# A change to a kernel

A Trainium2 kernel in Tile. Each change is traced through the code before it is run; then its result is given, and at the end why.

## The inputs

From the reference program:

~~~python
kernel_name = 'mk_conv_preact_d4_conv_nchw128_4a3cc7'
~~~

The reference program's inputs, by name, type and shape:

~~~text
x: float32 [8, 128, 64, 64]
L0_conv_conv_w: float32 [64, 64, 3, 3]
L0_conv_conv_b: float32 [64]
L0_conv_expand_w: float32 [64, 128]
L0_conv_concat_w: float32 [128, 64]
L0_conv_concat_b: float32 [64]
L0_conv_ln_g: float32 [64]
L0_conv_ln_b: float32 [64]
L0_conv_in_w: float32 [64, 256]
L0_conv_in_b: float32 [256]
L0_conv_conv1d_w: float32 [3, 128]
L0_conv_conv1d_b: float32 [128]
L0_conv_xproj_w: float32 [128, 36]
L0_conv_dt_w: float32 [4, 128]
L0_conv_dt_b: float32 [128]
L0_conv_A_log: float32 [128, 16]
L0_conv_D_ssm: float32 [128]
L0_conv_out_w: float32 [128, 64]
L0_conv_out_b: float32 [64]
L1_conv_w_down: float32 [128, 128, 9]
L1_conv_w_up: float32 [128, 128, 9]
L1_conv_w_right: float32 [128, 128, 9]
L1_conv_w_left: float32 [128, 128, 9]
L2_conv_w1: float32 [128, 128, 5, 1]
L2_conv_w3: float32 [128, 1, 3, 1]
L2_conv_w4: float32 [128, 3, 1, 8]
L3_conv_offset_w: float32 [27, 128, 3, 3]
L3_conv_offset_b: float32 [27]
L3_conv_dcn_w: float32 [128, 128, 3, 3]
L3_conv_dcn_b: float32 [128]
L3_conv_gamma: float32 [128]
L3_conv_beta: float32 [128]
~~~

## The kernel

This version passes the check below. Parts that the changes do not touch are left out, as marked.

~~~python
from contextlib import ExitStack
import numpy as np
import concourse.bass as bass
import concourse.tile as tile
from concourse import mybir
from concourse._compat import with_exitstack
from concourse.masks import make_identity
F32 = mybir.dt.float32
I32 = mybir.dt.int32
AF = mybir.ActivationFunctionType
ALU = mybir.AluOpType
PSUM = bass.MemoryType.PSUM
DRAM = bass.MemoryType.DRAM
P = 128
B, C, H, W = 8, 128, 64, 64
HW = H * W
NB2 = B // 2
GC, D, DI, N, R, KC = 64, 64, 128, 16, 4, 3
T = 512
TR = T // W
NCH = HW // T
KK = 9
SIDE = H + 3
NT = HW // P
@with_exitstack
def conv_preact_kernel(ctx: ExitStack, tc: tile.TileContext, a: dict, out: bass.AP):
    nc = tc.nc
    x_in = a["x"].rearrange("b c h w -> b c (h w)")
    y_out = out.rearrange("b c h w -> b c (h w)")
    const = ctx.enter_context(tc.tile_pool(name="const", bufs=1))
    dram = ctx.enter_context(tc.tile_pool(name="dram", bufs=1, space=DRAM))
    ident = const.tile([P, P], F32, name="ident")
    make_identity(nc, ident)
    gmat = const.tile([P, P], F32, name="gmat")
    nc.gpsimd.memset(gmat, 0.25)
# ... lines 36 to 44 left out
    eps = const.tile([P, 1], F32, name="eps")
    nc.gpsimd.memset(eps, 1e-5)
    x1d = [dram.tile([C, HW], F32, name=f"x1d{b}") for b in range(B)]
    x2d = [dram.tile([C, HW], F32, name=f"x2d{b}") for b in range(B)]
    od = [dram.tile([C, HW], F32, name=f"od{b}") for b in range(B)]
    x3d = [dram.tile([C, HW], F32, name=f"x3d{b}") for b in range(B)]
    tables = [dram.tile([SIDE * SIDE, 4 * C], F32, name=f"table{b}") for b in range(B)]
    norm1 = const.tile([P, B, 2], F32, name="norm1")
    layer0(tc, a, ident, gmat, x_in, x1d, norm1)
    norm2 = {}
    with tc.tile_pool(name="x", bufs=1) as xp, tc.tile_pool(name="l1", bufs=2) as w2, tc.tile_pool(
        name="l1ps", bufs=4, space=PSUM
    ) as pp, tc.manual_schedule():
        X = [xp.tile([P, HW, NB2], F32, name=f"X{i}") for i in range(2)]
        for i in range(2):
            run(load_x(tc, w2, x1d, norm1, X[i], i))
        run(propagate(tc, a, w2, pp, X))
        for b in range(B):
            st = w2.tile([P, NCH, 6], F32, name="st2")
            run(residual(tc, w2, x1d, x2d, X[b // NB2], b, st))
            norm2[b] = group_norm(tc, w2, pp, gmat, eps, st, "ps_gn")
            keep = const.tile([P, 2], F32, name=f"norm2_{b}")
            for i in range(2):
                nc.vector.tensor_copy(keep[:, i : i + 1], norm2[b][i])
            norm2[b] = keep[:, 0:1], keep[:, 1:2]
    st = const.tile([P, B * NCH, 6], F32, name="bn_st")
    with tc.tile_pool(name="l2w", bufs=1) as wp, tc.tile_pool(name="l2", bufs=2) as w2, tc.tile_pool(
        name="l3", bufs=2) as w3, tc.tile_pool(name="l2ps", bufs=1, space=PSUM) as p2, tc.tile_pool(
        name="l3ps", bufs=2, space=PSUM
    ) as p3, tc.tile_pool(name="l3pr", bufs=1, space=PSUM) as pr, tc.manual_schedule():
        two = Layer2(tc, a, ident, gmat, eps, x2d, x3d, tables, norm2, wp, w2, p2)
        three = Layer3(tc, a, ident, tables, od, st, wp, w3, p3, pr)
        plans = {}
        for b in range(B):
            for when, what in two.plan(b).items():
                plans.setdefault(b * two.TICKS + when, []).extend(what)
        for n in range(min(plans), (B + 1) * two.TICKS):
            b, i = n // two.TICKS - 1, n % two.TICKS
            if b >= 0:
                three.tick(b, i, two.done[b])
            for f in plans.pop(n, ()):
                f()
        while three.late:
            three.tick()
    finish(tc, a, eps, od, x3d, y_out, st, const)
def layer0(tc, a, ident, gmat, x_in, x1d, norm1):
    nc = tc.nc
    CH = 2 * T
    CR = CH // W
    NCK = HW // CH
    with ExitStack() as ctx:
        wp = ctx.enter_context(tc.tile_pool(name="l0w", bufs=1))
        w2 = ctx.enter_context(tc.tile_pool(name="l0", bufs=2))
        pu = ctx.enter_context(tc.tile_pool(name="l0u", bufs=2, space=PSUM))
        pdt = ctx.enter_context(tc.tile_pool(name="l0dt", bufs=1, space=PSUM))
        py = ctx.enter_context(tc.tile_pool(name="l0y", bufs=1, space=PSUM))
        pg = ctx.enter_context(tc.tile_pool(name="l0g", bufs=1, space=PSUM))
        def load(name, shape, *parts):
            t = wp.tile(shape, F32, name=name)
            for sl, src in parts:
                nc.sync.dma_start(t[sl], src)
            return t
        ALL, LO, HI = slice(0, P), slice(0, 64), slice(64, P)
        both = lambda src: ((LO, src), (HI, src))
# ... lines 109 to 111 left out
        xproj_w = load("xproj_w", [DI, R + 2 * N], (ALL, a["xproj_w"]))
        xdt_t = load("xdt_t", [R, DI], (slice(0, R), a["xdt_t"]))
        dt_w = load("dt_w", [R, DI], (slice(0, R), a["dt_w"]))
        concat_b = load("concat_b", [P, 1], *both(a["concat_b"]))
        ln_g = load("ln_g", [P, 1], *both(a["ln_g"]))
        ln_b = load("ln_b", [P, 1], *both(a["ln_b"]))
        in_b = load("in_b", [DI, 2], (ALL, a["in_b"]))
        c1_w = load("c1_w", [DI, KC], (ALL, a["conv1d_w"]))
        c1_rows = load("c1_rows", [P, KC * DI], (ALL, a["conv1d_rows"].to_broadcast([P, KC * DI])))
        c1_b = load("c1_b", [DI, 1], (ALL, a["conv1d_b"]))
        dt_b = load("dt_b", [DI, 1], (ALL, a["dt_b"]))
# ... lines 123 to 128 left out
        with tc.manual_schedule():
            nc.scalar.preload_act_table_set("exp_and_others")
            nc.vector.tensor_add(out_b, out_b, concat_b)
            eps = wp.tile([P, 1], F32, name="eps0")
            nc.gpsimd.memset(eps, 1e-5)
            def ps_g(name):
                return pg.tile([P, T], F32, tag="g", name=name)
            avg = wp.tile([P, P], F32, name="avg")
# ... lines 137 to 139 left out
            ps = ps_g("ps_ec")
            nc.tensor.matmul(ps[LO, 0:D], lhsT=expand_t, rhs=concat_w, start=True, stop=True)
            ec = wp.tile([D, D], F32, name="ec")
            nc.vector.tensor_copy(ec, ps[LO, 0:D])
            row = wp.tile([D, 1], F32, name="row")
            nc.vector.reduce_sum(row, ec, axis=mybir.AxisListType.X)
            nc.vector.tensor_scalar_mul(row, row, -1.0 / D)
            ecc = wp.tile([D, D], F32, name="ecc")
# ... lines 148 to 150 left out
            cbc = wp.tile([P, 1], F32, name="cbc")
# ... lines 152 to 159 left out
            w_k = wp.tile([P, KC, DI], F32, name="w_k")
# ... lines 161 to 163 left out
            b_xc = wp.tile([DI, KC], F32, name="b_xc")
# ... lines 165 to 170 left out
            w_dt = wp.tile([DI, DI], F32, name="w_dt")
            nc.vector.tensor_copy(w_dt, ps[:, 0:DI])
            w_bc = wp.tile([DI, 2, 8, N], F32, name="w_bc")
# ... lines 174 to 179 left out
            quad = wp.tile([P, 32], F32, name="quad")
# ... lines 181 to 183 left out
            m_u = wp.tile([P, 4, 8, N], F32, name="m_u")
# ... lines 185 to 187 left out
            m_dt = wp.tile([P, 4, 8, N], F32, name="m_dt")
# ... lines 189 to 191 left out
            m_y = wp.tile([P, 4, 32], F32, name="m_y")
# ... lines 193 to 201 left out
            def norm_product(mv, gm, name):
# ... lines 203 to 205 left out
                dm = w2.tile([P, 3], F32, name=f"{name}_dm")
# ... lines 207 to 216 left out
            S = {}
            events = {}
            variances = []
            def logs(halves):
                for e, ln in halves:
                    nc.scalar.activation(ln, e, AF.Ln, bias=1.0)
                for v, _ in variances:
                    nc.scalar.activation(v, v, AF.Ln, bias=eps)
                nc.scalar.preload_act_table_set("exp_and_others")
                for v, rs in variances:
                    nc.scalar.activation(rs, v, AF.Exp, scale=-0.5)
                variances.clear()
            def at(when, what):
                events.setdefault(when, []).append(what)
            def plan_stats(b, t0):
                st = w2.tile([P, 8, 6], F32, name="st0")
                def part(i):
                    xs = w2.tile([P, T], F32, name="x_st")
                    nc.sync.dma_start(xs, x_in[b][:, i * T : (i + 1) * T])
                    at_next = lambda: nc.vector.bn_stats(st[:, i, :], xs)
                    return at_next
                def done():
                    mv = w2.tile([P, 2], F32, name="mv0")
                    nc.vector.bn_aggr(mv, st.rearrange("p a s -> p (a s)"))
                    gm = w2.tile([P, 1], F32, name="gm0")
                    rs = w2.tile([P, 1], F32, name="rs0")
                    variances.append((norm_product(mv, gm, "n0"), rs))
                    norm0[b] = gm, rs
# ... lines 245 to 249 left out
            def plan_chunk(c):
# ... lines 251 to 257 left out
                def load_x():
                    s["xr"] = w2.tile([P, CR + 2, W], F32, name="xr", bufs=4)
                    nc.sync.dma_start(
                        s["xr"][:, first : first + n_rows, :], x_in[b].rearrange("p (r w) -> p r w", w=W)[:, lo:hi, :]
                    )
                def normalize():
                    gm, rs = norm0[b]
                    s["xn"] = w2.tile([P, CR + 2, W], F32, name="xn", bufs=4)
                    sl = slice(first, first + n_rows)
                    nc.vector.tensor_scalar(s["xn"][:, sl, :], s["xr"][:, sl, :], gm, rs, ALU.subtract, ALU.mult)
                def half_x(h, rows=LO):
                    return s["xn"][rows, 1 + 8 * h : 9 + 8 * h, :].rearrange("p r w -> p (r w)")
                def t_product():
                    ps = ps_g("ps_t")
                    for h, sl in enumerate((LO, HI)):
                        nc.tensor.matmul(ps[sl, :], lhsT=ecc, rhs=half_x(h), start=True, stop=True)
                    s["tc"] = w2.tile([P, T], F32, name="tcen")
                    s["sq"] = w2.tile([P, T], F32, name="sq")
                    nc.scalar.activation(s["sq"], ps, AF.Square, bias=cbc)
                    nc.scalar.activation(s["tc"], ps, AF.Identity, bias=cbc)
                def t_var():
                    ps = ps_g("ps_var")
                    nc.tensor.matmul(ps, lhsT=avg, rhs=s["sq"], start=True, stop=True)
                    nc.scalar.copy(s["sq"], ps)
                    variances.append((s["sq"], s["sq"]))
                def t_norm():
                    q = s["q"] = w2.tile([P, KC - 1 + T], F32, name="q")
                    if g == 0:
                        nc.gpsimd.memset(q[LO, 0 : KC - 1], 0.0)
                    nc.gpsimd.tensor_mul(q[:, KC - 1 :], s["tc"], s["sq"])
                def t_edge():
                    q = s["q"]
                    if g:
                        nc.scalar.copy(q[LO, 0 : KC - 1], S[c - 1]["q"][HI, T:])
                    nc.scalar.copy(q[HI, 0 : KC - 1], q[LO, T:])
                def xs_product(h):
                    q, sl = s["q"], (LO, HI)[h]
                    if h == 0:
                        s["xz"] = w2.tile([DI, 4, T], F32, name="xz", bufs=1)
# ... lines 297 to 306 left out
                def z_product(h):
                    q, sl = s["q"], (LO, HI)[h]
                    ps = ps_g("ps_z")
                    nc.tensor.matmul(ps, lhsT=in_w[sl, DI:], rhs=q[sl, KC - 1 :], start=True, stop=True)
                    nc.scalar.activation(s["xz"][:, 2 + h], ps, AF.Identity, bias=in_b[:, 1:2])
                def silu():
                    act = w2.tile([DI, 4, T], F32, name="act", bufs=3)
                    nc.scalar.activation(act, s["xz"], AF.Silu)
                    nc.scalar.preload_act_table_set("exp_and_others")
                    s["xc"], s["zs"] = act[:, 0:2], act[:, 2:4]
                def v_product(h):
                    if h == 0:
                        s["e"] = w2.tile([DI, 2, T], F32, name="e", bufs=1)
                        s["rv"] = w2.tile([DI, 2, T], F32, name="rv", bufs=1)
                    ps = ps_g("ps_v")
                    nc.tensor.matmul(ps, lhsT=w_dt, rhs=s["xc"][:, h], start=True, stop=True)
                    nc.scalar.activation(s["e"][:, h], ps, AF.Abs, bias=dt_b)
                    nc.scalar.activation(s["rv"][:, h], ps, AF.Relu, bias=dt_b)
                def v_exp():
                    nc.scalar.activation(s["e"], s["e"], AF.Exp, scale=-1.0)
                def v_log():
                    s["ln"] = w2.tile([DI, 2, T], F32, name="ln", bufs=1)
                    logs([(s["e"], s["ln"])])
                def v_round():
                    s["w"] = w2.tile([DI, 2, T], F32, name="w", bufs=1)
                    nc.vector.tensor_scalar(s["w"], s["e"], 1.0, 1.0, ALU.add, ALU.subtract)
                def v_sum(h):
                    if h == 0:
                        s["dt"] = w2.tile([DI, 2, T], F32, name="dt")
                        s["u"] = w2.tile([DI, 2, T], F32, name="u")
                    w, dt = s["w"][:, h], s["dt"][:, h]
                    nc.gpsimd.tensor_sub(w, s["e"][:, h], w)
                    nc.gpsimd.tensor_add(w, w, s["ln"][:, h])
                    nc.gpsimd.tensor_add(dt, w, s["rv"][:, h])
                    nc.gpsimd.tensor_mul(s["u"][:, h], dt, s["xc"][:, h])
                def bc_product(i, h):
                    if i == 0:
                        s["bc", h] = w2.tile([P, 2, T], F32, name="bc", bufs=3)
                    ps = ps_g("ps_bc")
                    nc.tensor.matmul(
                        ps, lhsT=w_bc[:, i].rearrange("p d n -> p (d n)"), rhs=s["xc"][:, h], start=True, stop=True
                    )
                    nc.scalar.copy(s["bc", h][:, i], ps)
                def y_gate(h):
                    y = s["y", h] = w2.tile([DI, T], F32, name="y", bufs=3)
                    nc.vector.scalar_tensor_tensor(y, s["xc"][:, h], d_ssm, s["ps_y", h], ALU.mult, ALU.add)
                def y_mul(h):
                    y = s["y", h]
                    nc.gpsimd.tensor_mul(y, y, s["zs"][:, h])
                taps = [4] + [k for k in range(9) if k != 4]
                def conv_taps(ks):
                    if 4 in ks:
                        s["ps_c"] = ps_g("ps_c")
                        s["res"] = w2.tile([P, 2, T], F32, name="res")
# ... lines 361 to 377 left out
                def y_product():
                    ps = ps_g("ps_o")
                    for h, sl in enumerate((LO, HI)):
                        nc.tensor.matmul(ps[sl], lhsT=ec, rhs=half_x(h), start=True, stop=False)
                    for h, sl in enumerate((LO, HI)):
                        nc.tensor.matmul(ps[sl], lhsT=out_w, rhs=s["y", h], start=False, stop=True)
                    for h, sl in enumerate((LO, HI)):
                        nc.scalar.activation(s["res"][LO, h], ps[sl], AF.Relu, bias=out_b[sl])
                def out_add():
                    res = s["res"]
                    xr = s["xr"][:, 1 : 1 + CR, :].rearrange("p r w -> p (r w)")
                    res = res.rearrange("p h t -> p (h t)")
                    nc.gpsimd.tensor_add(res, res, xr)
                    nc.sync.dma_start(x1d[b][:, g * CH : (g + 1) * CH], res)
                def out_stats():
                    if g == 0:
                        s["st"] = w2.tile([P, 8, 6], F32, name="st1")
                    else:
                        s["st"] = S[c - 1]["st"]
                    for h in range(2):
                        nc.vector.bn_stats(s["st"][:, 2 * g + h, :], s["res"][:, h])
                def out_norm():
                    mv = w2.tile([P, 2], F32, name="mv1")
                    nc.vector.bn_aggr(mv, s["st"].rearrange("p a s -> p (a s)"))
                    variances.append((norm_product(mv, norm1[:, b, 0:1], "n1"), norm1[:, b, 1:2]))
                def also(f, *args):
                    return lambda: f(*args)
# ... lines 405 to 433 left out
            def where(i):
                return i // 16, i // 8 % 2, i // 2 % 4, 2 * (i % 2)
            steps = {}
            def spread(i, ps, mask, src):
                c, h, r, j0 = where(i)
                for j in (0, 1):
                    q = slice(32 * (j0 + j), 32 * (j0 + j) + 32)
                    nc.tensor.matmul(
                        ps[:, j, :],
                        lhsT=mask[q, r].rearrange("p d n -> p (d n)"),
                        rhs=S[c][src][q, h, :],
                        start=True, stop=True,
                    )
            def step_u(i):
                steps[i]["bc"] = pu.tile([P, 2, T], F32, name="u_ps")
                spread(i, steps[i]["bc"], m_u, "u")
            def step_dt(i):
                steps[i] = {"dt": pdt.tile([P, 2, T], F32, name="dt_ps")}
                spread(i, steps[i]["dt"], m_dt, "dt")
            def step_decay(i):
                da = steps[i]["da"] = w2.tile([P, 2, T], F32, name="da", bufs=3)
                nc.scalar.activation(da, steps[i]["dt"], AF.Exp)
            def step_scan(i):
                c, h, r, j0 = where(i)
                s, st = S[c], steps[i]
                if r == 0 and j0 == 0:
                    s["carry", h] = w2.tile([P, 4, 4], F32, name="carry")
# ... lines 461 to 463 left out
                hb = st["hb"] = w2.tile([P, 2, T], F32, name="hb", bufs=5)
# ... lines 465 to 474 left out
            def step_carry(i):
                c, h, r, j0 = where(i)
                nc.scalar.copy(S[c]["carry", h][:, r, j0 : j0 + 2], steps[i]["hb"][:, :, T - 1])
            def step_weigh(i):
                c, h, r, j0 = where(i)
                hb = steps[i]["hb"]
                nc.gpsimd.tensor_mul(hb, hb, S[c]["bc", h][:, 1].unsqueeze(1).to_broadcast([P, 2, T]))
            def round_sum(i):
                c, h, r, _ = where(i)
                if r == 0:
                    S[c]["ps_y", h] = py.tile([DI, T], F32, name="ps_y")
                for j in range(4):
                    nc.tensor.matmul(
                        S[c]["ps_y", h][32 * j : 32 * j + 32, :],
                        lhsT=m_y[:, r, :],
                        rhs=steps[i + j // 2]["hb"][:, j % 2, :],
                        start=(r == 0), stop=(r == 3),
                    )
# ... lines 493 to 515 left out
def run(thread):
    for _ in thread:
        pass
def load_x(tc, pool, x1d, norm1, X, group):
    nc = tc.nc
    E = 2 * T
    for i in range(NB2):
        b = group * NB2 + i
        gm, rs = norm1[:, b, 0:1], norm1[:, b, 1:2]
        shift = pool.tile([P, 1], F32, name="shift")
        nc.vector.scalar_tensor_tensor(shift, gm, -1.0, rs, ALU.mult, ALU.mult)
        for s in range(0, HW, E):
            x = pool.tile([P, E], F32, name="x1_in", bufs=4)
# ... lines 529 to 531 left out
def propagate(tc, a, wp, psum, X):
    nc = tc.nc
    K, PAD = 9, 4
    for name in ("w_down", "w_up", "w_right", "w_left"):
        w = wp.tile([P, K, P], F32, tag="w_dir", name=name, bufs=2)
# ... lines 537 to 542 left out
        for s in range(1, H):
            cur = H - 1 - s if reverse else s
            prev = cur + 1 if reverse else cur - 1
            for v in views:
                ps = psum.tile([P, W, NB2], F32, name="ps_l1")
# ... lines 548 to 558 left out
def group_norm(tc, pool, psum, gmat, eps, st, tag):
    nc = tc.nc
    mv = pool.tile([P, 2], F32, name="gn_mv")
    nc.vector.bn_aggr(mv, st.rearrange("p a s -> p (a s)"))
    ps = psum.tile([P, T], F32, tag=tag, name="gn_ps")
    nc.tensor.matmul(ps[:, 0:1], lhsT=gmat, rhs=mv[:, 0:1], start=True, stop=True)
    n = pool.tile([P, 4], F32, name="gn", bufs=4)
    gm, rs, shift, dm = (n[:, i : i + 1] for i in range(4))
    nc.vector.tensor_copy(gm, ps[:, 0:1])
    nc.vector.tensor_sub(dm, mv[:, 0:1], gm)
    nc.vector.scalar_tensor_tensor(rs, dm, dm, mv[:, 1:2], ALU.mult, ALU.add)
    nc.tensor.matmul(ps[:, 1:2], lhsT=gmat, rhs=rs, start=True, stop=True)
    nc.scalar.activation(rs, ps[:, 1:2], AF.Sqrt, bias=eps)
    nc.vector.reciprocal(rs, rs)
    nc.vector.scalar_tensor_tensor(shift, gm, -1.0, rs, ALU.mult, ALU.mult)
    return rs, shift
def residual(tc, pool, x1d, x2d, X, b, st):
    nc = tc.nc
    for g in range(NCH):
        s = slice(g * T, (g + 1) * T)
        x1 = pool.tile([P, T], F32, name="x1", bufs=4)
        nc.sync.dma_start(x1, x1d[b][:, s])
        x2 = pool.tile([P, T], F32, name="x2", bufs=4)
        (nc.vector if g % 2 else nc.gpsimd).tensor_add(x2, x1, X[:, s, b % NB2])
        nc.sync.dma_start(x2d[b][:, s], x2)
        nc.vector.bn_stats(st[:, g, :], x2)
        yield
class Layer2:
    TICKS = 96
    def __init__(self, tc, a, ident, gmat, eps, x2d, x3d, tables, norm2, wp, w2, pp):
        self.tc, self.ident, self.gmat, self.eps = tc, ident, gmat, eps
        self.x2d, self.x3d, self.tables, self.norm2 = x2d, x3d, tables, norm2
        self.w2, self.pp = w2, pp
        nc = self.nc = tc.nc
        self.w1 = wp.tile([P, 5, P], F32, name="w1")
        nc.sync.dma_start(self.w1, a["w1"])
        self.w3 = wp.tile([P, 3], F32, name="w3")
        nc.sync.dma_start(self.w3, a["w3"])
        w4s = wp.tile([P, 3, 8], F32, name="w4s")
        nc.sync.dma_start(w4s, a["w4"])
        self.w4 = wp.tile([P, 3, P], F32, name="w4")
        for k in range(3):
            nc.vector.tensor_copy(
                self.w4[:, k, :].rearrange("p (i g) -> p i g", g=8),
                w4s[:, k, :].unsqueeze(1).to_broadcast([P, 16, 8]),
            )
        self.offw = wp.tile([P, KK, 32], F32, name="offw")
        nc.vector.memset(self.offw, 0.0)
        nc.sync.dma_start(self.offw[:, :, 0 : 3 * KK], a["offset_w"])
        self.offb = wp.tile([P, 1], F32, name="offb")
        nc.vector.memset(self.offb, 0.0)
        for j in range(4):
            nc.sync.dma_start(self.offb[32 * j : 32 * j + 3 * KK], a["offset_b"])
        base_i = w2.tile([P, NT, 3, 3, 2], I32, tag="fi", name="base_i", bufs=1)
        for half in range(2):
            sl = slice(half * 64, half * 64 + 64)
            nc.gpsimd.iota(
                base_i[sl, :, :, :, 0], pattern=[[2, NT], [1, 3], [0, 3]],
                base=half - 1, channel_multiplier=0,
            )
            nc.gpsimd.iota(
                base_i[sl, :, :, :, 1], pattern=[[0, NT], [0, 3], [1, 3]],
                base=-1, channel_multiplier=1,
            )
        self.base = wp.tile([P, NT, 2 * KK], F32, name="base")
        nc.vector.tensor_copy(self.base, base_i.rearrange("p t i j c -> p t (i j c)"))
        zero = wp.tile([SIDE, 2, C], F32, name="zero")
        nc.vector.memset(zero, 0.0)
        for b in range(B):
            tab = tables[b].rearrange("(y x) (q c) -> x y q c", x=SIDE, c=C)
            for q in range(4):
                gone = []
                for d in (q // 2, q % 2):
                    gone.append([(0, 2 - d), (2 - d + H, SIDE)])
                for y0, y1 in gone[0]:
                    nc.sync.dma_start(tab[:, y0:y1, q, :], zero[:, 0 : y1 - y0, :])
                yv = slice(2 - q // 2, 2 - q // 2 + H)
                for x0, x1 in gone[1]:
                    nc.sync.dma_start(
                        tab[x0:x1, yv, q, :].rearrange("x y c -> y x c"),
                        zero[0:H, 0 : x1 - x0, :],
                    )
        self.done = {}
    def plan(self, b):
        nc, w2, pp = self.nc, self.w2, self.pp
        events = {}
        def at(when, f, *args):
            events.setdefault(when, []).append(lambda: f(*args))
        rows = lambda ap: ap.rearrange("p (r w) -> p r w", w=W)
        x2_rows, x3_rows = rows(self.x2d[b]), rows(self.x3d[b])
        S = {}
        def x2_load(g):
            lo, hi = max(0, g * TR - 1), min(H, g * TR + TR + 3)
            S["x2", g] = w2.tile([P, TR + 4, W], F32, name="x2", bufs=3)
            at_ = lo - (g * TR - 1)
            nc.sync.dma_start(S["x2", g][:, at_ : at_ + hi - lo, :], x2_rows[:, lo:hi, :])
            S["in", g] = lo, hi, at_
        def x2_norm(g):
            rs, shift = self.norm2[b]
            lo, hi, at_ = S["in", g]
            S["xn", g] = w2.tile([P, TR + 4, W], F32, name="xn2")
            sl = slice(at_, at_ + hi - lo)
            nc.scalar.activation(S["xn", g][:, sl, :], S["x2", g][:, sl, :], AF.Identity, bias=shift, scale=rs)
        def t1_product(g):
            r0 = g * TR
            first, last = (r0 + 1 if g else 0), min(H, r0 + TR + 1)
            t1 = S["t1", g] = w2.tile([P, TR + 2, W], F32, name="t1")
            if g == 0:
                nc.vector.memset(t1[:, 0, :], 0.0)
            else:
                nc.scalar.copy(t1[:, 0:2, :], S["t1", g - 1][:, TR : TR + 2, :])
            if last < r0 + TR + 1:
                nc.vector.memset(t1[:, TR + 1, :], 0.0)
            for a0, a1 in ([(0, 1)] if g == 0 else []) + [(r0 + 1, last)]:
                ps = pp.tile([P, TR, W], F32, tag="l2a", name="ps_t1")
                for k in (2, 0, 1, 3, 4):
                    o0, o1 = max(a0, 2 - k), min(a1, H + 2 - k)
                    if o0 >= o1:
                        continue
                    i0 = k - 2 - (r0 - 1)
                    nc.tensor.matmul(
                        ps[:, o0 - a0 : o1 - a0, :],
                        lhsT=self.w1[:, k, :],
                        rhs=S["xn", g][:, i0 + o0 : i0 + o1, :],
                        start=(k == 2),
                        stop=(k == 4),
                    )
                nc.scalar.copy(t1[:, a0 - r0 + 1 : a1 - r0 + 1, :], ps[:, 0 : a1 - a0, :])
        def t4_product(g):
            ps = S["t4", g] = pp.tile([P, TR, W], F32, tag="l2b", name="ps_t4")
            for k in (1, 0, 2):
                dx = 2 * (k - 1)
                c0, c1 = max(0, -dx), min(W, W - dx)
                nc.tensor.matmul(
                    ps[:, :, c0:c1],
                    lhsT=self.w4[:, k, :],
                    rhs=S["xn", g][:, 1 : 1 + TR, c0 + dx : c1 + dx],
                    start=(k == 1),
                    stop=(k == 2),
                )
        def t3_start(g):
            acc = S["acc", g] = pp.tile([P, TR, W], F32, tag="l2a", name="ps_t3")
            nc.scalar.activation(acc, S["t1", g][:, 0:TR, :], AF.Identity, scale=self.w3[:, 0:1])
        def t3_gate(g):
            acc, t1, t4 = S["acc", g], S["t1", g], S["t4", g]
            nc.vector.scalar_tensor_tensor(acc, t1[:, 1 : 1 + TR, :], self.w3[:, 1:2], acc, ALU.mult, ALU.add)
            t3 = w2.tile([P, TR, W], F32, name="t3")
            nc.vector.scalar_tensor_tensor(t3, t1[:, 2 : 2 + TR, :], self.w3[:, 2:3], acc, ALU.mult, ALU.add)
            nc.vector.tensor_mul(t4, t3, t4)
            nc.vector.tensor_add(t3, S["x2", g][:, 1 : 1 + TR, :], t4)
            S["x3", g] = t3.rearrange("p r w -> p (r w)")
            nc.sync.dma_start(self.x3d[b][:, g * T : (g + 1) * T], S["x3", g])
        def x3_stats(g):
            if g == 0:
                S["st"] = w2.tile([P, NCH, 6], F32, name="st3")
            nc.vector.bn_stats(S["st"][:, g, :], S["x3", g])
        def x3_norm_stats():
            S["n3"] = group_norm(self.tc, w2, pp, self.gmat, self.eps, S["st"], "l2a")
        HR = H // 2
        def x3_load(u):
            r0 = u * HR
            lo, hi = max(0, r0 - 1), min(H, r0 + HR + 1)
            S["x3h"] = w2.tile([P, HR + 2, W], F32, name="x3h", bufs=1)
            S["at"] = slice(lo - (r0 - 1), hi - (r0 - 1))
            nc.sync.dma_start(S["x3h"][:, S["at"], :], x3_rows[:, lo:hi, :])
        def x3_norm():
            rs, shift = S["n3"]
            v = S["x3h"][:, S["at"], :]
            nc.scalar.activation(v, v, AF.Identity, bias=shift, scale=rs)
        def tokens(t0):
            tab = self.tables[b].rearrange("(y x) (q c) -> x y q c", x=SIDE, c=C)
            ps = pp.tile([P, 4, P], F32, tag="l2a", name="ps_tok")
            for j in range(4):
                r = 1 + 2 * ((t0 + j) % (NT // 2))
                nc.tensor.transpose(
                    ps[:, j, :], S["x3h"][:, r : r + 2, :].rearrange("p r w -> p (r w)"), self.ident
                )
            tok = w2.tile([P, 4, C], F32, name="tok")
            nc.scalar.copy(tok, ps)
            for q in range(4):
                dy, dx = q // 2, q % 2
                for r in range(2):
                    y0 = 2 * t0 + r + 2 - dy
                    nc.sync.dma_start(
                        tab[2 - dx : 2 - dx + W, y0 : y0 + 7 : 2, q, :],
                        tok[r * W : (r + 1) * W, :, :],
                    )
        def offsets(ks, u):
            if 4 in ks:
                S["off"] = pp.tile([P, TR, W], F32, tag="l2b", name="ps_off")
            for k in ks:
                dy, dx = k // 3 - 1, k % 3 - 1
                c0, c1 = max(0, -dx), min(W, W - dx)
                for j in range(4):
                    r0 = u * HR + j * TR
                    o0, o1 = max(0, -(r0 + dy)), min(TR, H - r0 - dy)
                    i0 = 1 + j * TR + dy
                    nc.tensor.matmul(
                        S["off"][32 * j : 32 * j + 32, o0:o1, c0:c1],
                        lhsT=self.offw[:, k, :],
                        rhs=S["x3h"][:, i0 + o0 : i0 + o1, c0 + dx : c1 + dx],
                        start=(k == 4),
                        stop=(k == KK - 1),
                    )
        def offsets_out(u):
            omc = w2.tile([P, T], F32, name="omc", bufs=1)
            nc.scalar.activation(omc, S["off"].rearrange("p r w -> p (r w)"), AF.Identity, bias=self.offb)
            ps = pp.tile([P, 4, 4, 32], F32, tag="l2a", name="ps_om")
            for m in range(4):
                nc.tensor.transpose(
                    ps[:, m].rearrange("p j o -> p (j o)"), omc[:, m * P : (m + 1) * P], self.ident
                )
            if u == 0:
                S["om"] = w2.tile([P, NT, 3 * KK], F32, name="om", bufs=1)
            om = S["om"][:, u * 16 : u * 16 + 16, :].rearrange("p (j m) o -> p m j o", m=4)
            for m in range(4):
                nc.scalar.copy(om[:, m], ps[:, m, :, 0 : 3 * KK])
        def yx(ap):
            v = ap.rearrange("p t (k c) -> p t k c", c=2)
            return v[:, :, :, 0], v[:, :, :, 1]
        def tile18(name):
            return w2.tile([P, NT, 2 * KK], F32, name=name, bufs=1)
        def positions():
            pos = S["pos"] = tile18("pos")
            nc.vector.tensor_add(pos, S["om"][:, :, 0 : 2 * KK], self.base)
            nc.vector.tensor_scalar(pos, pos, -2.0, float(H), ALU.max, ALU.min)
            S["mask"] = w2.tile([P, NT, KK], F32, name="mask", bufs=1)
            nc.scalar.activation(S["mask"], S["om"][:, :, 2 * KK :], AF.Sigmoid)
        def floors():
            fi = w2.tile([P, NT, 2 * KK], I32, name="fi", bufs=1)
            nc.vector.tensor_copy(fi, S["pos"])
            fl = S["fl"] = tile18("fl")
            nc.vector.tensor_copy(fl, fi)
            up = S["up"] = tile18("up")
            nc.vector.tensor_tensor(up, fl, S["pos"], ALU.is_gt)
            nc.vector.tensor_sub(fl, fl, up)
        def fractions():
            nc.vector.tensor_sub(S["pos"], S["pos"], S["fl"])
            nc.vector.tensor_scalar(S["up"], S["pos"], -1.0, 1.0, ALU.mult, ALU.add)
            S["wgt"] = w2.tile([P, NT, KK, 4], F32, name="wgt")
            S["idx"] = w2.tile([P, NT, KK], I32, name="idx")
            fy, fx = yx(S["fl"])
            lin = S["lin"] = w2.tile([P, NT, KK], F32, name="lin", bufs=1)
            nc.vector.scalar_tensor_tensor(lin, fy, float(SIDE), fx, ALU.mult, ALU.add)
            nc.vector.tensor_scalar_add(S["idx"], lin, float(2 * SIDE + 2))
        def weights(dy):
            lo, hi = S["up"], S["pos"]
            nc.vector.tensor_mul(S["lin"], S["mask"], yx((lo, hi)[dy])[0])
            for dx, w in enumerate((lo, hi)):
                nc.vector.tensor_mul(S["wgt"][:, :, :, 2 * dy + dx], S["lin"], yx(w)[1])
            if dy:
                self.done[b] = S["idx"], S["wgt"]
        for g in range(NCH):
            t = 4 * g
# ... lines 813 to 821 left out
        for u in range(2):
            t = 44 + 16 * u
            if u:
                at(t - 1, x3_load, u)
            at(t, x3_norm)
            for i in range(4):
                at(t + 3 + 2 * i, tokens, 16 * u + 4 * i)
            for i, ks in enumerate(((4, 0, 1), (2, 3, 5), (6, 7, 8))):
                at(t + 4 + 2 * i, offsets, ks, u)
            at(t + 11, offsets_out, u)
# ... lines 832 to 835 left out
        at(82, weights, 1)
        return events
class Layer3:
    PAIR, G3, WT = 2, 3, 16
    def __init__(self, tc, a, ident, tables, od, st, wp, w2, pp, pr_pool):
        nc = self.nc = tc.nc
        self.ident, self.tables, self.od, self.st = ident, tables, od, st
        self.w2, self.pp, self.pr_pool = w2, pp, pr_pool
        self.dcn_w = wp.tile([P, KK, P], F32, name="dcn_w")
        nc.sync.dma_start(self.dcn_w, a["dcn_w"])
        self.dcn_b = wp.tile([P, 1], F32, name="dcn_b")
        nc.sync.dma_start(self.dcn_b, a["dcn_b"])
        self.late = {}
        self.n = 0
    def later(self, ticks, f, *args):
        self.late.setdefault(self.n + ticks, []).append(lambda: f(*args))
    def gather(self, b, t, k0, idx, wgt):
        nc, G3 = self.nc, self.G3
        if k0 == 0 and t % self.WT == 0:
            self.wps = self.pp.tile([P, self.WT, KK, 3], F32, name="wps", bufs=1)
            nc.scalar.copy(self.wps, wgt[:, t : t + self.WT, :, 0:3])
        if k0 == 0 and t % self.PAIR == 0:
            self.samp = self.w2.tile([P, KK, self.PAIR * P], F32, name="samp")
        got = self.w2.tile([P, G3, 4, C], F32, name="got", bufs=7)
        for k in range(G3):
            nc.gpsimd.indirect_dma_start(
                out=got[:, k, :, :].rearrange("p q c -> p (q c)"),
                out_offset=None,
                in_=self.tables[b],
                in_offset=bass.IndirectOffsetOnAxis(ap=idx[:, t, k0 + k : k0 + k + 1], axis=0),
            )
        for k in range(G3):
            nc.scalar.activation(
                got[:, k, 3, :], got[:, k, 3, :], AF.Identity, scale=wgt[:, t, k0 + k, 3:4]
            )
        prod = self.pr_pool.tile([P, 2, T], F32, name="prod")
        prod = prod[:, :, 0 : G3 * C].rearrange("p q (k c) -> p k q c", c=C)
        w = self.wps[:, t % self.WT, k0 : k0 + G3, :]
        nc.vector.tensor_mul(prod, got[:, :, 0:2, :], w[:, :, 0:2].unsqueeze(3).to_broadcast([P, G3, 2, C]))
        nc.vector.tensor_mul(
            got[:, :, 2, :], got[:, :, 2, :], w[:, :, 2].unsqueeze(2).to_broadcast([P, G3, C])
        )
        nc.vector.tensor_add(prod[:, :, 0, :], prod[:, :, 0, :], got[:, :, 2, :])
        nc.vector.tensor_add(got[:, :, 1, :], prod[:, :, 1, :], got[:, :, 3, :])
        nc.vector.tensor_add(got[:, :, 0, :], prod[:, :, 0, :], got[:, :, 1, :])
        self.later(1, self.turn, got, self.samp, k0, t % self.PAIR * P)
        if k0 + G3 == KK and t % self.PAIR == self.PAIR - 1:
            self.later(3, self.convolve, b, t + 1 - self.PAIR, self.samp)
    def turn(self, got, samp, k0, col):
        nc = self.nc
        ps = self.pp.tile([P, self.G3, P], F32, name="ps_s")
        for k in range(self.G3):
            nc.tensor.transpose(ps[:, k, :], got[:, k, 0, :], self.ident)
        nc.scalar.copy(samp[:, k0 : k0 + self.G3, col : col + P], ps)
    def convolve(self, b, t0, samp):
        nc, N2 = self.nc, self.PAIR * P
        ps = self.pp.tile([P, N2], F32, name="ps_o", bufs=1)
        for k in range(KK):
            nc.tensor.matmul(
                ps, lhsT=self.dcn_w[:, k, :], rhs=samp[:, k, :], start=(k == 0), stop=(k == KK - 1)
            )
        if t0 % 4 == 0:
            self.out = self.w2.tile([P, T], F32, name="o_out")
        o = self.out[:, t0 % 4 * P : t0 % 4 * P + N2]
        nc.scalar.activation(o, ps, AF.Identity, bias=self.dcn_b)
        if t0 % 4:
            self.later(2, self.store, b, t0 // 4, self.out)
    def store(self, b, g, out):
        self.nc.sync.dma_start(self.od[b][:, g * T : (g + 1) * T], out)
        self.nc.vector.bn_stats(self.st[:, b * NCH + g, :], out)
    def tick(self, b=None, i=0, data=None):
        if b is not None:
            self.gather(b, i // 3, i % 3 * self.G3, *data)
        for f in self.late.pop(self.n, ()):
            f()
        self.n += 1
def finish(tc, a, eps, od, x3d, y_out, st, wp):
    nc = tc.nc
    E = 2 * T
    gamma = wp.tile([P, 1], F32, name="gamma")
    nc.sync.dma_start(gamma, a["gamma"])
    beta = wp.tile([P, 1], F32, name="beta")
    nc.sync.dma_start(beta, a["beta"])
    mv = wp.tile([P, 2], F32, name="bn_mv")
    nc.vector.bn_aggr(mv, st.rearrange("p a s -> p (a s)"))
    sc = wp.tile([P, 1], F32, name="bn_sc")
    nc.scalar.activation(sc, mv[:, 1:2], AF.Sqrt, bias=eps)
    nc.vector.reciprocal(sc, sc)
    nc.vector.tensor_mul(sc, sc, gamma)
    with tc.tile_pool(name="l3e", bufs=4) as ep:
        for b in range(B):
            for g in range(HW // E):
                s = slice(g * E, (g + 1) * E)
                x3 = ep.tile([P, E], F32, name="x3")
                nc.sync.dma_start(x3, x3d[b][:, s])
                v = ep.tile([P, E], F32, name="o_in")
                nc.sync.dma_start(v, od[b][:, s])
                nc.vector.tensor_scalar(v, v, mv[:, 0:1], sc, ALU.subtract, ALU.mult)
                nc.scalar.activation(v, v, AF.Identity, bias=beta)
                nc.vector.scalar_tensor_tensor(v, v, 0.1, v, ALU.mult, ALU.max)
                nc.gpsimd.tensor_add(x3, x3, v)
                nc.scalar.dma_start(y_out[b][:, s], x3)
def layouts(i):
    col = lambda v: v.reshape(-1, 1)
    return {
        "x": i["x"],
        "conv_w": i["L0_conv_conv_w"].transpose(1, 2, 3, 0).reshape(GC, 9, GC),
        "conv_b": col(i["L0_conv_conv_b"]),
        "expand_t": i["L0_conv_expand_w"].transpose(1, 0),
        "concat_w": i["L0_conv_concat_w"],
        "concat_b": col(i["L0_conv_concat_b"]),
        "ln_g": col(i["L0_conv_ln_g"]),
        "ln_b": col(i["L0_conv_ln_b"]),
        "in_w": i["L0_conv_in_w"],
        "in_b": i["L0_conv_in_b"].reshape(2, DI).transpose(1, 0),
        "conv1d_rows": i["L0_conv_conv1d_w"].reshape(1, -1),
        "conv1d_w": i["L0_conv_conv1d_w"].transpose(1, 0),
        "conv1d_b": col(i["L0_conv_conv1d_b"]),
        "xproj_w": i["L0_conv_xproj_w"],
        "xdt_t": i["L0_conv_xproj_w"][:, 0:R].transpose(1, 0),
        "dt_w": i["L0_conv_dt_w"],
        "dt_b": col(i["L0_conv_dt_b"]),
        "A_log": i["L0_conv_A_log"],
        "D_ssm": col(i["L0_conv_D_ssm"]),
        "out_w": i["L0_conv_out_w"],
        "out_b": col(i["L0_conv_out_b"]),
        "w_down": i["L1_conv_w_down"].transpose(1, 2, 0),
        "w_up": i["L1_conv_w_up"].transpose(1, 2, 0),
# ... lines 964 to 975 left out
def kernel(**inputs):
# ... lines 977 to 980 left out
    for name, v in layouts({k: np.asarray(v) for k, v in inputs.items()}).items():
        v = np.ascontiguousarray(v)
        arrays[f"in_{name}"] = v
        args[name] = nc.dram_tensor(f"in_{name}", v.shape, mybir.dt.from_np(v.dtype), kind="ExternalInput").ap()
    out = nc.dram_tensor("out", (B, C, H, W), F32, kind="ExternalOutput").ap()
# ... lines 986 to 989 left out
~~~

## The check

Each version is built for the chip and then run in the instruction-level simulator with its race detector on. The run must end, and the outputs must be finite and agree with the reference within bounds. A version can fail by a data race, a semaphore race, a deadlock, NaN or inf, wrong values, a read of memory that it has not written, or a refusal by the build. The simulator fills memory that was never written with NaN and refuses most reads of bytes that still belong to an earlier tile. Tile gives a tile its slot at its first write; tiles of one tag take their slots in the order in which the code first writes them, while other ready work may be reordered; a deadlock over slots is found when the kernel is built.

## Change 1, to the kernel above

~~~diff
--- before.py
+++ after.py
@@ -21,6 +21,8 @@
 NCH = HW // T
 KK = 9
 SIDE = H + 3
+DEEP = H + 4
+WP = W + 2
 NT = HW // P
 @with_exitstack
 def conv_preact_kernel(ctx: ExitStack, tc: tile.TileContext, a: dict, out: bass.AP):
@@ -48,7 +50,7 @@
     x2d = [dram.tile([C, HW], F32, name=f"x2d{b}") for b in range(B)]
     od = [dram.tile([C, HW], F32, name=f"od{b}") for b in range(B)]
     x3d = [dram.tile([C, HW], F32, name=f"x3d{b}") for b in range(B)]
-    tables = [dram.tile([SIDE * SIDE, 4 * C], F32, name=f"table{b}") for b in range(B)]
+    tables = [dram.tile([SIDE * DEEP, 2 * C], F32, name=f"table{b}") for b in range(B)]
     norm1 = const.tile([P, B, 2], F32, name="norm1")
     layer0(tc, a, ident, gmat, x_in, x1d, norm1)
     norm2 = {}
@@ -69,11 +71,11 @@
             norm2[b] = keep[:, 0:1], keep[:, 1:2]
     st = const.tile([P, B * NCH, 6], F32, name="bn_st")
     with tc.tile_pool(name="l2w", bufs=1) as wp, tc.tile_pool(name="l2", bufs=2) as w2, tc.tile_pool(
-        name="l3", bufs=2) as w3, tc.tile_pool(name="l2ps", bufs=1, space=PSUM) as p2, tc.tile_pool(
-        name="l3ps", bufs=2, space=PSUM
-    ) as p3, tc.tile_pool(name="l3pr", bufs=1, space=PSUM) as pr, tc.manual_schedule():
+        name="l3", bufs=2) as w3, tc.tile_pool(name="l2ps", bufs=2, space=PSUM) as p2, tc.tile_pool(
+        name="l3ps", bufs=3, space=PSUM
+    ) as p3, tc.manual_schedule():
         two = Layer2(tc, a, ident, gmat, eps, x2d, x3d, tables, norm2, wp, w2, p2)
-        three = Layer3(tc, a, ident, tables, od, st, wp, w3, p3, pr)
+        three = Layer3(tc, a, ident, tables, od, st, wp, w3, p3)
         plans = {}
         for b in range(B):
             for when, what in two.plan(b).items():
@@ -622,22 +624,16 @@
             )
         self.base = wp.tile([P, NT, 2 * KK], F32, name="base")
         nc.vector.tensor_copy(self.base, base_i.rearrange("p t i j c -> p t (i j c)"))
-        zero = wp.tile([SIDE, 2, C], F32, name="zero")
+        zero = wp.tile([DEEP, 4, C], F32, name="zero")
         nc.vector.memset(zero, 0.0)
         for b in range(B):
-            tab = tables[b].rearrange("(y x) (q c) -> x y q c", x=SIDE, c=C)
-            for q in range(4):
-                gone = []
-                for d in (q // 2, q % 2):
-                    gone.append([(0, 2 - d), (2 - d + H, SIDE)])
-                for y0, y1 in gone[0]:
-                    nc.sync.dma_start(tab[:, y0:y1, q, :], zero[:, 0 : y1 - y0, :])
-                yv = slice(2 - q // 2, 2 - q // 2 + H)
-                for x0, x1 in gone[1]:
-                    nc.sync.dma_start(
-                        tab[x0:x1, yv, q, :].rearrange("x y c -> y x c"),
-                        zero[0:H, 0 : x1 - x0, :],
-                    )
+            tab = tables[b].rearrange("(x y) (s c) -> x y s c", y=DEEP, c=C)
+            for y0 in (0, 2 + H):
+                nc.sync.dma_start(tab[:, y0 : y0 + 2, :, :], zero[0:SIDE].rearrange("p (y s) c -> p y s c", s=2))
+            for x, s in ((0, 0), (0, 1), (1, 0), (SIDE - 2, 1), (SIDE - 1, 0), (SIDE - 1, 1)):
+                nc.sync.dma_start(tab[x, 2 : 2 + H, s, :], zero[0:H, 0, :])
+        self.x3h = wp.tile([P, H // 2 + 2, WP], F32, name="x3h")
+        nc.vector.memset(self.x3h, 0.0)
         self.done = {}
     def plan(self, b):
         nc, w2, pp = self.nc, self.w2, self.pp
@@ -685,7 +681,7 @@
                     )
                 nc.scalar.copy(t1[:, a0 - r0 + 1 : a1 - r0 + 1, :], ps[:, 0 : a1 - a0, :])
         def t4_product(g):
-            ps = S["t4", g] = pp.tile([P, TR, W], F32, tag="l2b", name="ps_t4")
+            ps = S["t4", g] = pp.tile([P, TR, W], F32, tag="l2b", name="ps_t4", bufs=1)
             for k in (1, 0, 2):
                 dx = 2 * (k - 1)
                 c0, c1 = max(0, -dx), min(W, W - dx)
@@ -718,45 +714,45 @@
         def x3_load(u):
             r0 = u * HR
             lo, hi = max(0, r0 - 1), min(H, r0 + HR + 1)
-            S["x3h"] = w2.tile([P, HR + 2, W], F32, name="x3h", bufs=1)
+            S["x3h"] = self.x3h
             S["at"] = slice(lo - (r0 - 1), hi - (r0 - 1))
-            nc.sync.dma_start(S["x3h"][:, S["at"], :], x3_rows[:, lo:hi, :])
+            nc.sync.dma_start(S["x3h"][:, S["at"], 1 : 1 + W], x3_rows[:, lo:hi, :])
         def x3_norm():
             rs, shift = S["n3"]
-            v = S["x3h"][:, S["at"], :]
+            v = S["x3h"][:, S["at"], 1 : 1 + W]
             nc.scalar.activation(v, v, AF.Identity, bias=shift, scale=rs)
-        def tokens(t0):
-            tab = self.tables[b].rearrange("(y x) (q c) -> x y q c", x=SIDE, c=C)
-            ps = pp.tile([P, 4, P], F32, tag="l2a", name="ps_tok")
-            for j in range(4):
-                r = 1 + 2 * ((t0 + j) % (NT // 2))
-                nc.tensor.transpose(
-                    ps[:, j, :], S["x3h"][:, r : r + 2, :].rearrange("p r w -> p (r w)"), self.ident
-                )
-            tok = w2.tile([P, 4, C], F32, name="tok")
-            nc.scalar.copy(tok, ps)
-            for q in range(4):
-                dy, dx = q // 2, q % 2
-                for r in range(2):
-                    y0 = 2 * t0 + r + 2 - dy
-                    nc.sync.dma_start(
-                        tab[2 - dx : 2 - dx + W, y0 : y0 + 7 : 2, q, :],
-                        tok[r * W : (r + 1) * W, :, :],
-                    )
+        def tokens(u, g):
+            tab = self.tables[b].rearrange("(x y) (s c) -> x y s c", y=DEEP, c=C)
+            if g % 2 == 0:
+                S["tok"] = w2.tile([P, 4, 2, C], F32, name="tok")
+            tok = S["tok"]
+            ps = pp.tile([P, 2, 2, P], F32, tag="l2a", name="ps_tok")
+            x3 = S["x3h"][:, 1 : 1 + HR, :].rearrange("p (h r) w -> p r h w", h=2)
+            for j in range(2):
+                for s in range(2):
+                    nc.tensor.transpose(ps[:, j, s, :], x3[:, 2 * g + j, :, 1 + s : 1 + s + W], self.ident)
+            j0 = 2 * (g % 2)
+            nc.scalar.copy(tok[:, j0 : j0 + 2], ps)
+            if j0 == 0:
+                return
+            for h in range(2):
+                y0 = 2 + u * HR + h * (HR // 2) + 2 * g - 2
+                lo = h * W
+                nc.sync.dma_start(tab[2 : 2 + W, y0 : y0 + 4, :, :], tok[lo : lo + W])
+                nc.sync.dma_start(tab[1:2, y0 : y0 + 4, 1, :], tok[lo : lo + 1, :, 0, :])
         def offsets(ks, u):
             if 4 in ks:
-                S["off"] = pp.tile([P, TR, W], F32, tag="l2b", name="ps_off")
+                S["off"] = pp.tile([P, TR, W], F32, tag="l2b", name="ps_off", bufs=1)
             for k in ks:
                 dy, dx = k // 3 - 1, k % 3 - 1
-                c0, c1 = max(0, -dx), min(W, W - dx)
                 for j in range(4):
                     r0 = u * HR + j * TR
                     o0, o1 = max(0, -(r0 + dy)), min(TR, H - r0 - dy)
                     i0 = 1 + j * TR + dy
                     nc.tensor.matmul(
-                        S["off"][32 * j : 32 * j + 32, o0:o1, c0:c1],
+                        S["off"][32 * j : 32 * j + 32, o0:o1, :],
                         lhsT=self.offw[:, k, :],
-                        rhs=S["x3h"][:, i0 + o0 : i0 + o1, c0 + dx : c1 + dx],
+                        rhs=S["x3h"][:, i0 + o0 : i0 + o1, 1 + dx : 1 + dx + W],
                         start=(k == 4),
                         stop=(k == KK - 1),
                     )
@@ -799,8 +795,8 @@
             S["idx"] = w2.tile([P, NT, KK], I32, name="idx")
             fy, fx = yx(S["fl"])
             lin = S["lin"] = w2.tile([P, NT, KK], F32, name="lin", bufs=1)
-            nc.vector.scalar_tensor_tensor(lin, fy, float(SIDE), fx, ALU.mult, ALU.add)
-            nc.vector.tensor_scalar_add(S["idx"], lin, float(2 * SIDE + 2))
+            nc.vector.scalar_tensor_tensor(lin, fx, float(DEEP), fy, ALU.mult, ALU.add)
+            nc.vector.tensor_scalar_add(S["idx"], lin, float(2 * DEEP + 2))
         def weights(dy):
             lo, hi = S["up"], S["pos"]
             nc.vector.tensor_mul(S["lin"], S["mask"], yx((lo, hi)[dy])[0])
@@ -824,8 +820,8 @@
             if u:
                 at(t - 1, x3_load, u)
             at(t, x3_norm)
-            for i in range(4):
-                at(t + 3 + 2 * i, tokens, 16 * u + 4 * i)
+            for i in range(8):
+                at(t + 3 + i, tokens, u, i)
             for i, ks in enumerate(((4, 0, 1), (2, 3, 5), (6, 7, 8))):
                 at(t + 4 + 2 * i, offsets, ks, u)
             at(t + 11, offsets_out, u)
@@ -837,10 +833,10 @@
         return events
 class Layer3:
     PAIR, G3, WT = 2, 3, 16
-    def __init__(self, tc, a, ident, tables, od, st, wp, w2, pp, pr_pool):
+    def __init__(self, tc, a, ident, tables, od, st, wp, w2, pp):
         nc = self.nc = tc.nc
         self.ident, self.tables, self.od, self.st = ident, tables, od, st
-        self.w2, self.pp, self.pr_pool = w2, pp, pr_pool
+        self.w2, self.pp = w2, pp
         self.dcn_w = wp.tile([P, KK, P], F32, name="dcn_w")
         nc.sync.dma_start(self.dcn_w, a["dcn_w"])
         self.dcn_b = wp.tile([P, 1], F32, name="dcn_b")
@@ -864,20 +860,14 @@
                 in_=self.tables[b],
                 in_offset=bass.IndirectOffsetOnAxis(ap=idx[:, t, k0 + k : k0 + k + 1], axis=0),
             )
+        w = self.wps[:, t % self.WT, k0 : k0 + G3, :]
+        nc.vector.tensor_mul(
+            got[:, :, 0:3, :], got[:, :, 0:3, :], w.unsqueeze(3).to_broadcast([P, G3, 3, C])
+        )
         for k in range(G3):
             nc.scalar.activation(
                 got[:, k, 3, :], got[:, k, 3, :], AF.Identity, scale=wgt[:, t, k0 + k, 3:4]
             )
-        prod = self.pr_pool.tile([P, 2, T], F32, name="prod")
-        prod = prod[:, :, 0 : G3 * C].rearrange("p q (k c) -> p k q c", c=C)
-        w = self.wps[:, t % self.WT, k0 : k0 + G3, :]
-        nc.vector.tensor_mul(prod, got[:, :, 0:2, :], w[:, :, 0:2].unsqueeze(3).to_broadcast([P, G3, 2, C]))
-        nc.vector.tensor_mul(
-            got[:, :, 2, :], got[:, :, 2, :], w[:, :, 2].unsqueeze(2).to_broadcast([P, G3, C])
-        )
-        nc.vector.tensor_add(prod[:, :, 0, :], prod[:, :, 0, :], got[:, :, 2, :])
-        nc.vector.tensor_add(got[:, :, 1, :], prod[:, :, 1, :], got[:, :, 3, :])
-        nc.vector.tensor_add(got[:, :, 0, :], prod[:, :, 0, :], got[:, :, 1, :])
         self.later(1, self.turn, got, self.samp, k0, t % self.PAIR * P)
         if k0 + G3 == KK and t % self.PAIR == self.PAIR - 1:
             self.later(3, self.convolve, b, t + 1 - self.PAIR, self.samp)
@@ -885,8 +875,14 @@
         nc = self.nc
         ps = self.pp.tile([P, self.G3, P], F32, name="ps_s")
         for k in range(self.G3):
-            nc.tensor.transpose(ps[:, k, :], got[:, k, 0, :], self.ident)
-        nc.scalar.copy(samp[:, k0 : k0 + self.G3, col : col + P], ps)
+            for q in range(4):
+                nc.tensor.matmul(
+                    ps[:, k, :], lhsT=got[:, k, q, :], rhs=self.ident, is_transpose=True,
+                    start=(q == 0), stop=(q == 3),
+                )
+        self.later(1, self.keep, ps, samp, k0, col)
+    def keep(self, ps, samp, k0, col):
+        self.nc.scalar.copy(samp[:, k0 : k0 + self.G3, col : col + P], ps)
     def convolve(self, b, t0, samp):
         nc, N2 = self.nc, self.PAIR * P
         ps = self.pp.tile([P, N2], F32, name="ps_o", bufs=1)
@@ -894,12 +890,15 @@
             nc.tensor.matmul(
                 ps, lhsT=self.dcn_w[:, k, :], rhs=samp[:, k, :], start=(k == 0), stop=(k == KK - 1)
             )
+        self.later(1, self.bias, b, t0, ps)
+    def bias(self, b, t0, ps):
+        N2 = self.PAIR * P
         if t0 % 4 == 0:
             self.out = self.w2.tile([P, T], F32, name="o_out")
         o = self.out[:, t0 % 4 * P : t0 % 4 * P + N2]
-        nc.scalar.activation(o, ps, AF.Identity, bias=self.dcn_b)
+        self.nc.scalar.activation(o, ps, AF.Identity, bias=self.dcn_b)
         if t0 % 4:
-            self.later(2, self.store, b, t0 // 4, self.out)
+            self.later(1, self.store, b, t0 // 4, self.out)
     def store(self, b, g, out):
         self.nc.sync.dma_start(self.od[b][:, g * T : (g + 1) * T], out)
         self.nc.vector.bn_stats(self.st[:, b * NCH + g, :], out)
~~~

### Trace

1. The diff, in order.
- New constants: `DEEP` = 68 and `WP` = 66.
- `tables` become [67*68, 256] instead of [67*67, 512].
- Pools: `l2ps` bufs 1→2, `l3ps` bufs 2→3, `l3pr` removed.
- `zero` becomes [68, 4, 128], and the border DMAs are rewritten.
- `x3h` moves to `wp` as one persistent [P, 34, 66] tile, memset once.
- Tag `l2b` gets `bufs=1` on both users.
- `tokens(u, g)` runs eight times per half, using two banks of `l2a`.
- `offsets` reads full width from the padded tile.
- `idx` becomes x-major.
- `gather` loses `prod` and leaves four weighted corners.
- `turn` sums the corners with transposing matmuls; `keep` and `bias` are split out one tick later.

2. PSUM banks. `l2a` has 2 slots and `l2b` has 1, giving 3. In `l3ps`, `wps` has `bufs=1` (16*9*3*4 = 1728 bytes, one bank), `ps_s` has 3 slots of 1536 bytes, and `ps_o` has `bufs=1`, giving 5. The total is 8 of 8. `ps_tok` [P,2,2,P] is 2048 bytes, exactly one bank. It fits.

3. SBUF grows by 4096 (two `tok`) + 1024 (`zero`) + 272 (`x3h`) bytes. The large tags are `got` 43008, `samp` 18432, the `l2` tags near 60 KiB, and weights near 14 KiB. This stays well under the roughly 208 KiB the Trainium skill gives as usable per partition (SBUF page).

4. Table meaning. Row (x, y) should hold pixel x-2+s at image row y-2. A gather of 4*C elements starting at row x*68+y takes (x,y,s=0), (x,y,s=1), (x,y+1,0), (x,y+1,1). That is q = 2*dy+dx, matching `S["wgt"][:, :, :, 2 * dy + dx]`. `idx` = fx*68+fy+138. At -2,-2 it is 0. At 64,64 it is 66*68+66 = 4554, whose second row 4555 is the last of 4556. Nothing goes out of bounds.

5. Is every table byte written? Rows y = 0, 1, 66, 67 come from `for y0 in (0, 2 + H)`, with shapes [67,2,2,128] on both sides. For y in 2..65, s=0 is image data for x in 2..65 and must be zero at 0, 1, 66. s=1 is image data for x in 1..64 and must be zero at 0, 65, 66. The tuple lists exactly (0,0), (0,1), (1,0), (65,1), (66,0), (66,1). `tokens` writes x = 2..65 for both s, and (1, s=1) through `tab[1:2, y0 : y0 + 4, 1, :]`. The double write at (65,1) puts zero over zero, because w=63, s=1 reads padded column 65. Both are tracked writes of one DRAM tile. Coverage is complete.

6. `tokens` by hand. For g=0, rows r=0,1 go into `tok[:, 0:2]` and it returns. For g=1, rows 2,3 go into `tok[:, 2:4]`, and for h=0, u=0, y0 = 2+0+0+2-2 = 2, so table rows 2..5 hold image rows 0..3. For g=7, u=1, h=1, y0 = 2+32+16+12 = 62, covering 62..65, image rows 60..63. Partition h*64+w matches `lo = h * W`. The DMA shapes [64,4,2,128] and [1,4,128] agree.

7. Can `transpose` take `x3[:, 2 * g + j, :, 1 + s : 1 + s + W]`, shape [P,2,64] with steps 16*66 and 1? It is a stationary operand of 128 columns with two free dims. The SBUF page gives operands several step/count pairs, dim 0 being the partitions, so the form is encodable. The builder's own shape check is not printed. Some doubt remains.

8. Padding in `x3h`. `memset` clears everything; load and normalize touch only `1 : 1 + W`, so columns 0 and 65 stay zero. Row 0 for u=0 and row 33 for u=1 can hold stale rows of an earlier half. `offsets` skips them: j=0, dy=-1, u=0 gives o0=1; r0=56, dy=1 gives o1=7. `tokens` reads rows 1..32 only. Centre tap k=4 comes first with all 8 rows and 64 columns, so it starts every element. Stale rows are never read.

9. Reuse of `x3h` across halves. For u=0, `tokens` runs at 47..54 and `offsets` at 48..52; `x3_load` for u=1 is at 59. For u=1, tokens end at 70 and `weights` at 82 sets `done`; the first gather is at tick 96. Tile orders the reload behind the readers of the same tile. The first `x3_load` event is in omitted lines of `plan`.

10. `gather` arithmetic. `w` is [P,3,3] in PSUM, broadcast over C; `got[:, :, 0:3, :]` is in SBUF. There is one PSUM input, and at most three free dims, as s3s3d3 allows. ScalarE scales corner 3, disjoint from 0:3. Both writers precede `turn`, and Tile supplies the waits.

11. Does the sum in `turn` accumulate? For each k, q=0 has start and q=1..3 have none. The Trainium skill's PSUM page says a transpose of 1- or 2-byte elements never accumulates. This data is fp32, for which that page reports that the transpose sets the bits, so a following write without start adds. Groups k=0,1,2 share a bank, but each finishes before the next one's start clears the bits, and finished data is kept. Input and output are both F32. The sum is w0..w3 times the corners, as before.

12. Tick order. A gather at n puts `turn` at n+1, `keep` at n+2, `convolve` at n+3, `bias` at n+4, `store` at n+5. `later` is called while `self.n` is still the current tick, so no callback lands in an already popped list. The last `keep` of a pair is one tick before `convolve`. `ps_o` is read at n+4, and the next `convolve` is at n+9. `ps_s` lives two ticks with three slots. `self.out` is made by `bias` at t0%4==0 and reused six ticks later. `while three.late` drains everything. No slot cycle appears.

13. The indirect DMA. `out` has 512 elements per partition while `in_` rows have 256. The row step comes from `in_`; the length must come from `out`. If the builder insists on equal rows, it refuses; if the length followed `in_`, half of `got` would not be filled. The Trainium skill does not say. The extra padding row in `DEEP` makes every such read in bounds, and the source overlap is only a read.

14. Weighing. Layout, borders, banks and tick order all close. Riskiest is the double-row gather; its bounds close through `float(2 * DEEP + 2)` and the 4556 rows. Builder limits at steps 7 and 13 are the remaining doubt, with refusal the likeliest failure. The forecast is a pass.

Verdict before the run: it passes the check (chance of passing: 73 in 100).

### Result

The version was refused by the build.

~~~text
AssertionError: matmul: the stationary operand (lhsT) lowers to [[2244, 128], [1056, 2], [1, 64]], which must be a [K, M] pattern with exactly one free dimension (got 3 dims including the partition dim); slice or rearrange lhsT so its free dims merge (the compiler back end: "RHS AP can only have one free dimension")
  line 986, in kernel: conv_preact_kernel(tc, args, out)
  line 88, in conv_preact_kernel: f()
  line 642, in <lambda>: events.setdefault(when, []).append(lambda: f(*args))
  line 733, in tokens: nc.tensor.transpose(ps[:, j, s, :], x3[:, 2 * g + j, :, 1 + s : 1 + s + W], self.ident)
~~~

## Trying a fix

The build refuses the stationary operand of the transpose in `tokens`: [[2244, 128], [1056, 2], [1, 64]] has two free dimensions where one is allowed. Step 7 held the form encodable and left only a doubt. The view `x3` splits rows by `h`, so its `h` step is 16 * 66 = 1056 while each window holds 64 elements; the two runs cannot merge. Neighbouring rows would not merge either, at pitch `WP` = 66. The change's `nc.tensor.transpose(ps[:, j, s, :], x3[...])` set it off. A repair must give each transpose one run of 64 columns and still fill partitions `h * W + w`. Splitting by `h` does so without a copy or another tile. The other printed stationary operands of the change, `got[:, k, q, :]`, `self.offw[:, k, :]` and `self.dcn_w[:, k, :]`, have one free dimension.

~~~diff
--- before.py
+++ after.py
@@ -731,5 +731,8 @@
             for j in range(2):
                 for s in range(2):
-                    nc.tensor.transpose(ps[:, j, s, :], x3[:, 2 * g + j, :, 1 + s : 1 + s + W], self.ident)
+                    for h in range(2):
+                        nc.tensor.transpose(
+                            ps[h * W : (h + 1) * W, j, s, :], x3[:, 2 * g + j, h, 1 + s : 1 + s + W], self.ident
+                        )
             j0 = 2 * (g % 2)
             nc.scalar.copy(tok[:, j0 : j0 + 2], ps)
~~~

Each operand now lowers to one run of 64, and the outputs start at partitions 0 and 64, as in `t_product`, so `tok` and its DMAs are unchanged. Eight transposes replace four per call, with no new tile or bank. The build stopped in `tokens`, before any gather, so the 512-element indirect read over 256-element rows and the summing transposes in `turn` remain untested. Those two are the larger risk; a pass is more likely than not. Chance of passing: 73 in 100.

The patched version was refused by the build.

~~~text
DOES NOT COMPILE: (Matmult: I-19360)Source Kernel "kernel:"File "kernel.py",line 734 [INTERNAL_ERROR] [NCC_IBIR151] PSUM partition on transpose matrix multiplication outputs must be 0, got partition 64 instead!
[cut]
~~~

### A second try, on top of the first

The first fault is gone: the operand with two free dimensions is no longer reported. The patch fell short, since splitting by `h` sent the transpose for h = 1 to `ps[64:128, j, s, :]`. The message, cut after its first frames, says that a transpose matmul must write from PSUM partition 0 and got 64, at line 734, in `tokens`. The rule names transposes only: `t_product` writes `ps[HI, :]`, also partition 64, by an ordinary matmul in a version that passes. A repair has to keep one free dimension in `lhsT` and leave the transpose mode. An ordinary matmul with `rhs=self.ident` gives lhsT.T @ identity, the same 64 by 128 block. The printed transposes in `turn` and `offsets_out` write all partitions from 0, so they stay.

~~~diff
--- before.py
+++ after.py
@@ -732,6 +732,10 @@
                 for s in range(2):
                     for h in range(2):
-                        nc.tensor.transpose(
-                            ps[h * W : (h + 1) * W, j, s, :], x3[:, 2 * g + j, h, 1 + s : 1 + s + W], self.ident
+                        nc.tensor.matmul(
+                            ps[h * W : (h + 1) * W, j, s, :],
+                            lhsT=x3[:, 2 * g + j, h, 1 + s : 1 + s + W],
+                            rhs=self.ident,
+                            start=True,
+                            stop=True,
                         )
             j0 = 2 * (g % 2)
~~~

The matmul takes one run of 64 columns and writes at partition 0 or 64, as `t_product` does. Each product is one value times 1.0 plus zeros, and every group is closed, so a later start clears bits but no data. Rounding of fp32 products is a small risk. The accumulating transposes in `turn` and the two-row gather have still not run; they hold most of the doubt, which stays below the odds of a pass. Chance of passing: 75 in 100.

The patched version passed the check.

The run confirms the matmul form, and with it the 512-element gather and the sums in `turn`, in the simulator; the patched version was not run on a chip. The patch cures the fault, giving up transpose mode in `tokens` for eight matmuls per call. "A repair must" and "A repair has to" are too strong: a contiguous SBUF copy would keep 128-column transposes from partition 0.

## Why change 1 failed

Change 1 broke the first of two build rules, and the first try broke the second; each rule comes from its message. The stationary operand of these fp32 matmuls takes exactly one free dimension after its free dims merge, and a transpose matmul, as the message puts it, must write PSUM from partition 0; the ordinary fp32 matmuls here, as in `t_product`, are not under the second rule.

Before the change, `S["x3h"][:, r : r + 2, :].rearrange("p r w -> p (r w)")` merged unpadded adjacent rows into one run of 128, and `ps[:, j, :]` started at partition 0, so both rules held.

On a chip. The build refuses this version, so no program exists and nothing reaches a chip.

The trace in hindsight. Step 7 asked the right question and quoted the operand, giving its 128 columns and "steps 16*66 and 1". It then answered from the SBUF page: "operands several step/count pairs", "so the form is encodable". That is a general operand form; it was assumed to cover the stationary operand of a matmul. Step 14 kept it as remaining doubt, with refusal the likeliest failure, but called the double-row gather the riskiest part, which it was not.

The printed code gave a hint: multi-dimensional lhsT sources are flattened first, as in `mask[q, r].rearrange("p d n -> p (d n)")`, and `got[:, k, q, :]` is already one run.

The first try relied on `t_product` for a start at partition 64, but that line is an ordinary matmul. The printed transposes of the kernel before the change all write from partition 0, so none showed that a transpose may start elsewhere.

Step 13's form, the 512-element output against 256-element table rows, remains in the patched version, and the build and simulator accepted it. Step 11's accumulation of fp32 transposes is inferred from the bits being set. The patched version keeps it and passed in the simulator.

To carry over. When a change alters a tile, or the view of it, that feeds a transpose or lhsT, write out the operand's step and count pairs and check that all free dims merge into one; a general limit on operand dims does not settle it. Whenever a transpose writes only some of the PSUM partitions, check that its output starts at partition 0: what an ordinary matmul may do there does not settle it for a transpose.
